# A change to a kernel

A Trainium2 kernel in raw Bass. Each change is traced through the code before it is run; then its result is given, and at the end why.

## The inputs

From the reference program:

~~~python
kernel_name = 'mk_adaln_d1_jaxref_r4_9c84b6'
~~~

The reference program's inputs, by name, type and shape:

~~~text
L0_attn_X: float32 [4, 512, 512]
L0_attn_W_in: float32 [1536, 512]
L0_attn_b_in: float32 [1536]
L0_attn_W_out: float32 [512, 512]
L0_attn_b_out: float32 [512]
L0_ffn_gate_w: float32 [64, 512]
L0_ffn_gu_w: float32 [64, 256, 512]
L0_ffn_dp_w: float32 [64, 512, 128]
L0_ffn_sh_gate_w: float32 [128, 512]
L0_ffn_sh_up_w: float32 [128, 512]
L0_ffn_sh_down_w: float32 [512, 128]
L0_ffn_sh_gate1_w: float32 [1, 512]
L0_c: float32 [4, 512]
L0_wmod: float32 [512, 3072]
~~~

## The kernel

This version passes the check below. Parts that the changes do not touch are left out, as marked.

~~~python
from contextlib import ExitStack
import numpy as np
import concourse.bass as bass
from concourse import mybir
ALU = mybir.AluOpType
ACT = mybir.ActivationFunctionType
F32 = mybir.dt.float32
BF16 = mybir.dt.bfloat16
I32 = mybir.dt.int32
U32 = mybir.dt.uint32
P = 128
BATCH = 4
SEQ = 512
D = 512
KC = D // P
TPB = SEQ // P
TOKENS = BATCH * SEQ
TILES = TOKENS // P
# ... lines 19 to 22 left out
INNER = 128
EV = EXPERTS + 1
GU = 2 * INNER
WROW = KC * GU + D
# ... lines 27 to 36 left out
assert AHEAD <= ROUND == PLAN - EXPERT_TILES
DUMMY_COL = EV * SLOT_COLS
BACK = 4
BY_PE = 6
# ... lines 41 to 46 left out
class Tally:
    def __init__(self, sem, start=0):
        self.sem, self.start, self.n = sem, start, 0
    def mark(self, ins):
        ins.then_inc(self.sem, 1)
        self.n += 1
        return self.start + self.n
def build(nc, x_in, w_in, b_col, b_row, w_out, b_out, gates, experts, c_t, w_mod, tables, rope_rows,
# ... lines 55 to 60 left out
    with ctx:
# ... lines 62 to 69 left out
        hT = region[0].rearrange("p (k s) -> p k s", k=KC)
        qT = region[1].rearrange("p (k s) -> p k s", k=KC)
        woa = region[2].rearrange("p (k s) -> p k s", k=KC)
        kv = region[3].rearrange("p (i d) -> p i d", i=TPB)
        kb, vb, rope_t, pool_t = (region[4][:, i * D:(i + 1) * D] for i in range(4))
        rope_q = [region[5][:, D:2 * D], region[5][:, 2 * D:3 * D]]
        shared_out = region[5][:, 3 * D:4 * D]
        shared_w = sb("shared_w", [P, WROW])
        shared_act = sb("shared_act", [P, SEQ])
        shared_inter = sb("shared_inter", [P, SEQ])
        square_junk = shared_act[:, :]
        wqkv = sb("wqkv", [P, KC * 3 * D])
        win = wqkv[:, :].rearrange("p (k e) -> p k e", k=KC)
# ... lines 83 to 90 left out
        h2T = sb("h2T", [P, KC, SEQ])
# ... lines 92 to 112 left out
        stats2 = sb("stats2", [P, TPB, 6])
        mean_var2 = sb("mean_var2", [P, TPB, 2])
# ... lines 115 to 117 left out
        krn = sb("krn", [P, TPB])
# ... lines 119 to 133 left out
        gate_sh = sb("gate_sh", [P, TILES])
# ... lines 135 to 140 left out
        arow = region[5][0:1, 0:D]
# ... lines 142 to 164 left out
        first = [h2T[0:BATCH, 3, :], shared_inter[0:BATCH, :]]
        mod_t = [shared_w[0:BATCH, i * D:(i + 1) * D] for i in range(3)]
        bank = [ctx.enter_context(nc.psum_tensor(f"bank{i}", [P, 512], F32)) for i in range(8)]
# ... lines 168 to 177 left out
        s_modw = sem("s_modw")
# ... lines 179 to 181 left out
        s_prefill = sem("s_prefill")
# ... lines 183 to 185 left out
        s_fill = sem("s_fill")
# ... lines 187 to 190 left out
        s_modr = sem("s_modr")
# ... lines 192 to 195 left out
        s_va = sem("s_va")
        s_vb = sem("s_vb")
# ... lines 198 to 203 left out
        s_res = sem("s_res")
        s_tpA = sem("s_tpA")
        s_hT = sem("s_hT")
        s_kv = sem("s_kv")
        s_kvr = sem("s_kvr")
# ... lines 209 to 213 left out
        s_qT = sem("s_qT")
        s_qro = sem("s_qro")
        s_as = sem("s_as")
        s_ar = sem("s_ar")
        s_arow = sem("s_arow")
        s_woa = sem("s_woa")
        s_o = sem("s_o")
        s_or = sem("s_or")
# ... lines 222 to 227 left out
        s_shi = sem("s_shi")
        s_shd = sem("s_shd")
        s_sht = sem("s_sht")
        s_shx = sem("s_shx")
        s_h2 = sem("s_h2")
        s_tpC = sem("s_tpC")
        s_h2T = sem("s_h2T")
        s_g = sem("s_g")
        s_gate = sem("s_gate")
        s_top = sem("s_top")
# ... lines 238 to 278 left out
        def x_at(g):
            return x[:, bass.ds(g * D, D)]
        def mod_row(m, b):
            return mod_rows[b, m * D:(m + 1) * D].unsqueeze(0).to_broadcast([P, D])
        def apart(eng):
            eng.nop(nofuse=True)
        def finish_h2(eng, b):
            eng.wait_ge(s_rows_b, 32 * (b + 1))
            eng.wait_ge(s_tpC, KC * (b + 1))
            for i in range(TPB):
                eng.tensor_tensor(h2[:, i, :], h2[:, i, :], rows_b[:, 0, :], ALU.mult).then_inc(s_h2m, 1)
                eng.wait_ge(s_h2m, TPB * b + i + 1)
                eng.tensor_tensor(h2[:, i, :], h2[:, i, :], rows_b[:, 1, :], ALU.add).then_inc(s_h2, 1)
# ... lines 292 to 295 left out
        def _(sp):
# ... lines 297 to 306 left out
            sp.dma_start(win[:, :, D:3 * D], w_in[:, :, D:3 * D]).then_inc(s_win[1], 16)
# ... lines 308 to 310 left out
            sp.dma_start(win[:, :, 0:D], w_in[:, :, 0:D]).then_inc(s_win[0], 16)
# ... lines 312 to 321 left out
            def store_rows(half):
                sp.wait_ge(s_modr, half + 1)
                sp.dma_start(mod_rows[:, :].rearrange("b (m d) -> b m d", m=NMOD)[:, 3 * half:3 * half + 3, :],
                             modr[half]).then_inc(s_modw, 16)
                sp.wait_ge(s_modw, 16 * (half + 1))
# ... lines 327 to 336 left out
                sp.dma_start(rows_g[:, b, :], mod_row(5, b)).then_inc(s_rows_g, 16)
            sp.dma_start(shared_w[:, :], experts[0]).then_inc(s_shw, 16)
            sp.wait_ge(s_fill, 3)
            sp.dma_start(slots[:, :].rearrange("(p c) w -> p (c w)", p=P), tbl[:, 0:EXPERTS * SLOT_COLS]).then_inc(s_prefill, 16)
            def next_rows_a(b):
# ... lines 342 to 351 stand in the diff
                sp.dma_start(w_view[b], wtok[:, :, :]).then_inc(s_ww, 16)
                if b + 1 < BATCH:
                    load_rows_b(b + 1)
            def load_w(e):
                slot = (e & (WSLOTS - 1)) * WROW
                sp.dma_start(wqkv[:, bass.ds(slot, WROW)], experts[bass.ds(e, 1)].rearrange("o p w -> (o p) w")).then_inc(s_w, 16)
# ... lines 358 to 368 left out
            with sp.Fori(WSLOTS + 1, EV) as e:
                done = sp.value_load(cum_i[0:1, bass.ds(e - WSLOTS, 1)], min_val=1, max_val=EXPERT_TILES)
                sp.wait_ge(s_d, done)
                apart(sp)
                sp.wait_ge(s_w, 16 * e - 16)
                apart(sp)
# ... lines 375 to 379 left out
            apart(sp)
# ... lines 381 to 393 left out
        def _(pool):
            pool.iota(tbl[:, :], pattern=[[0, DUMMY_COL + 1]], base=PAIRS, channel_multiplier=0).then_inc(s_fill, 1)
            pool.iota(pair[:, :, :], pattern=[[P * TOPK, TILES], [1, TOPK]], base=0, channel_multiplier=TOPK).then_inc(s_fill, 1)
            pool.iota(first_col[:, :], pattern=[[SLOT_COLS, EXPERTS]], base=0, channel_multiplier=0).then_inc(s_fill, 1)
            PRES = 2 * TPB
            def residual(b):
                t = Tally(s_pres, PRES * b)
                for i in range(TPB):
                    g = x_at(b * TPB + i)
                    pool.wait_ge(s_rows_a, 48 * (b + 1))
                    pool.wait_ge(s_xn, TPB * b + i + 1)
                    if i:
                        pool.wait_ge(s_res, TPB * b + i)
                    elif b:
                        pool.wait_ge(s_res, TPB * b)
                    apart(pool)
                    a = t.mark(pool.tensor_tensor(pool_t, xn[:, i, :], rows_a[:, 1, :], ALU.mult))
                    c = t.mark(pool.tensor_tensor(g, g, rows_a[:, 2, :], ALU.add))
                    pool.wait_ge(s_pres, c)
                    apart(pool)
                    pool.tensor_tensor(g, g, pool_t, ALU.add).then_inc(s_res, 1)
            def scatter(b):
                pool.wait_ge(s_place, b + 1)
                for i in range(TPB):
                    for k in range(TOPK):
                        pool.indirect_dma_start(
# ... lines 420 to 434 stand in the diff
            pool.wait_ge(s_ww, 16 * BATCH)
            pool.wait_ge(s_o, TPB * BATCH)
            def gather(t, s):
                if not (isinstance(t, int) and t < ROUND):
                    pool.wait_ge(s_T, t - ROUND + 1)
                    pool.wait_ge(s_wgt, t - ROUND + 1)
                apart(pool)
# ... lines 442 to 445 left out
            def put_rows(t, s):
                pool.wait_ge(s_sid, t + 1)
                pool.wait_ge(s_y, t + 1)
                apart(pool)
# ... lines 450 to 470 left out
        def _(sc):
            sc.wait_ge(s_small, 48)
            sc.activation(silu_c[:, :], cT[:, :], ACT.Silu).then_inc(s_silu, 1)
            def norm1(b):
                sc.wait_ge(s_mv, b + 1)
                if b:
                    sc.wait_ge(s_tpA, KC * b)
                    sc.wait_ge(s_res, TPB * b)
# ... lines 479 to 495 stand in the diff
                    if i == 0 and b >= 2:
                        sc.wait_ge(s_shi, b - 1)
                    if i or b:
                        sc.wait_ge(s_ksq, TPB * b + i)
                    sc.activation(square_junk, kb, ACT.Square, accum_out=ksq[:, i:i + 1]).then_inc(s_ksq, 1)
            def take_q(b, part=range(KC)):
                if b:
                    sc.wait_ge(s_o, TPB * b)
                for c in part:
                    sc.wait_ge(s_q, KC * b + c + 1)
                    sc.activation(qT[:, c, :], bank[4 + c % 2][:, :], ACT.Identity,
                                  bias=bqc[:, c:c + 1]).then_inc(s_qT, 1)
            def norm2(b):
                if b:
                    sc.wait_ge(s_h2w, 16 * b)
                sc.wait_ge(s_mv2, b + 1)
# ... lines 512 to 521 stand in the diff
                                  bias=secondc[:, KC * BATCH + at:KC * BATCH + at + 1]).then_inc(s_h2T, 1)
            def exponents(b):
                if b:
                    sc.wait_ge(s_wt, b)
                sc.wait_ge(s_top, b + 1)
                for i in range(TPB):
                    sc.activation(etop[:, i, :], logit[:, i, 1:EV], ACT.Exp, bias=ntop[:, i:i + 1]).then_inc(s_ex, 1)
                if b:
                    sc.wait_ge(s_gate, b)
                sc.activation(esh[:, :], logit[:, :, 0], ACT.Exp, scale=-1.0).then_inc(s_ex, 1)
            def shared_silu(b):
                sc.wait_ge(s_shg, b + 1)
                if b:
                    sc.wait_ge(s_shi, b)
                sc.wait_ge(s_ksq, TPB * min(b + 2, BATCH))
                sc.activation(shared_act[:, :], bank[2][:, :], ACT.Silu).then_inc(s_shs, 1)
# ... lines 538 to 561 stand in the diff
                    sc.wait_ge(s_G, t - 3)
                sc.activation(h2T[:, s % 4, :], bank[s % 2][:, :], ACT.Copy).then_inc(s_xT, 1)
            def silu(t, s):
                sc.wait_ge(s_G, t + 1)
# ... lines 566 to 591 left out
        def _(ve):
            def step(t, ins):
                ve.wait_ge(t.sem, t.mark(ins))
            t0 = Tally(s_v)
# ... lines 596 to 599 left out
            def one_over_root(t, n, to, last):
# ... lines 601 to 603 left out
                for i in range(3):
                    step(t, ve.scalar_tensor_tensor(out=corr[:, n, :], in0=to, scalar=-0.5, in1=to, op0=ALU.mult, op1=ALU.mult))
                    step(t, ve.tensor_tensor(corr[:, n, :], corr[:, n, :], var[:, n, :], ALU.mult))
                    done = ve.scalar_tensor_tensor(out=to, in0=corr[:, n, :], scalar=1.5, in1=to, op0=ALU.add, op1=ALU.mult)
                    if last is None or i < 2:
# ... lines 609 to 611 left out
            def stats1(b):
                t = Tally(s_vl, (2 * TPB + 12) * b)
                if b:
                    ve.wait_ge(s_xn, TPB * b)
                    ve.wait_ge(s_mv, b)
                for i in range(TPB):
                    a = t.mark(ve.bn_stats(stats[:, i, :], x_at(b * TPB + i)))
                for i in range(TPB):
                    ve.wait_ge(s_vl, a - TPB + 1 + i)
                    apart(ve)
                    c = t.mark(ve.bn_aggr(mean_var[:, i, :], stats[:, i, :]))
                ve.wait_ge(s_vl, c)
                step(t, ve.tensor_scalar(var[:, 0, :], mean_var[:, :, 1], LN_EPS, None, ALU.add))
                one_over_root(t, 0, rstd[:, :], None)
                ve.scalar_tensor_tensor(out=shift[:, :], in0=mean_var[:, :, 0], scalar=-1.0, in1=rstd[:, :],
                                        op0=ALU.mult, op1=ALU.mult).then_inc(s_mv, 1)
            ve.wait_ge(s_x0, 16)
            stats1(0)
# ... lines 630 to 633 left out
            step(t0, ve.tensor_scalar(first[1], mod_bank[1], 1.0, None, ALU.add))
            ve.nop().then_inc(s_first, 1)
            ve.wait_ge(s_modT, 1)
            ve.tensor_copy(firstc[:, :], bank[2][:, 0:2 * KC * BATCH]).then_inc(s_modv, 1)
            def away_from_zero(m, to):
# ... lines 639 to 643 left out
                step(t0, ve.tensor_scalar(mod_t[2], mod_t[0], -1.0, None, ALU.add))
                step(t0, ve.tensor_tensor(to, mod_t[2], mod_t[1], ALU.mult))
            away_from_zero(2, modr[0][:, 0, :])
            step(t0, ve.tensor_tensor(mod_t[0], bout_r, first[0], ALU.add))
            t0.mark(ve.tensor_tensor(modr[0][:, 1, :], modr[0][:, 0, :], first[1], ALU.mult))
            step(t0, ve.tensor_tensor(modr[0][:, 2, :], modr[0][:, 0, :], mod_t[0], ALU.mult))
# ... lines 650 to 660 stand in the diff
                        ve.wait_ge(s_kvp, TPB * b + i)
                    t.mark(ve.tensor_tensor(kb, bank[2][:, :], bias_kv[:, 0, :], ALU.add))
                    ve.wait_ge(s_va, t.start + t.n)
                    ve.nop().then_inc(s_kvr, 1)
                    t.mark(ve.tensor_tensor(rope_t[:, 0:HALF], kb[:, HALF:ROT], ksin[:, i, 0:HALF], ALU.mult))
                    c = t.mark(ve.tensor_tensor(rope_t[:, HALF:ROT], kb[:, 0:HALF], ksin[:, i, HALF:ROT], ALU.mult))
                    ve.wait_ge(s_va, c)
                    step(t, ve.tensor_tensor(kb[:, 0:ROT], kb[:, 0:ROT], kcos[:, i, :], ALU.mult))
                    step(t, ve.tensor_tensor(kb[:, 0:ROT], kb[:, 0:ROT], rope_t[:, 0:ROT], ALU.add))
                    ve.nop().then_inc(s_kro, 1)
                    ve.wait_ge(s_kv, 2 * TPB * b + 2 * i + 2)
                    step(t, ve.tensor_tensor(vb, bank[3][:, :], bias_kv[:, 1, :], ALU.add))
                    ve.nop().then_inc(s_kvr, 1)
# ... lines 674 to 686 stand in the diff
                if b:
                    ve.wait_ge(s_qro, 2 * b)
                t.mark(ve.tensor_tensor(rope_q[0], qT[:, 1, :], qsin[:, :], ALU.mult))
                c = t.mark(ve.tensor_tensor(rope_q[1], qT[:, 0, :], qsin[:, :], ALU.mult))
                ve.wait_ge(s_vq, c)
                t.mark(ve.tensor_tensor(qT[:, 0, :], qT[:, 0, :], qcos[:, :], ALU.mult))
                c = t.mark(ve.tensor_tensor(qT[:, 1, :], qT[:, 1, :], qcos[:, :], ALU.mult))
                ve.wait_ge(s_vq, c)
                ve.tensor_tensor(qT[:, 0, :], qT[:, 0, :], rope_q[0], ALU.subtract).then_inc(s_qro, 1)
                ve.tensor_tensor(qT[:, 1, :], qT[:, 1, :], rope_q[1], ALU.add).then_inc(s_qro, 1)
                assert t.n == VQ - 1, t.n
            def weigh_w_out(b):
                t = Tally(s_vq, VQ * b + VQ - 1)
# ... lines 700 to 706 stand in the diff
                    ve.wait_ge(s_woa, KC * b)
                step(t, ve.tensor_copy(asum[:, :], bank[6][:, 0:KC]))
                if b:
                    ve.wait_ge(s_o, TPB * b)
                for k in range(KC):
                    ve.scalar_tensor_tensor(out=woa[:, k, :], in0=wo[:, k, :], scalar=asum[:, k:k + 1],
                                            in1=rows_a[:, 0, :], op0=ALU.mult, op1=ALU.mult).then_inc(s_woa, 1)
            VD = 5 + TPB
            def places(b):
                t = Tally(s_vd, VD * b)
                flat = lambda a: a[:, :, :].rearrange("p i e -> p (i e)")
                ve.wait_ge(s_rk, TPB * (b + 1))
                ve.wait_ge(s_fill, 3)
                step(t, ve.tensor_copy(rank_i[:, :, :], bank[6][:, 8:8 + TPB * EV].rearrange("p (i e) -> p i e", e=EV)[:, :, 1:EV]))
                ve.nop().then_inc(s_rd, 1)
                t.mark(ve.tensor_scalar(flat(rank_p), flat(rank_i), P - 1, 10, ALU.bitwise_and, ALU.logical_shift_left))
                step(t, ve.tensor_scalar(flat(rank_c), flat(rank_i), 7, None, ALU.logical_shift_right))
                step(t, ve.tensor_tensor(flat(rank_c), flat(rank_c), flat(rank_p), ALU.bitwise_or))
                step(t, ve.tensor_tensor(rank_c[:, :, :], rank_c[:, :, :],
                                         first_col[:, :].unsqueeze(1).to_broadcast([P, TPB, EXPERTS]), ALU.bitwise_or))
                ve.scalar_tensor_tensor(out=key[:, :, :], in0=rank_c[:, :, :], scalar=1.0, in1=mask[:, :, 1:EV],
                                        op0=ALU.add, op1=ALU.mult).then_inc(s_key, 1)
                ve.wait_ge(s_key, b + 1)
                for i in range(TPB):
                    c = t.mark(ve.max(ktop[:, i, :], key[:, i, :]))
                if b >= 2:
                    ve.wait_ge(s_scat[b % 2], 16 * TOPK * TPB * (b // 2))
                ve.wait_ge(s_vd, c)
                ve.tensor_scalar(place[b % 2][:, :, :], ktop[:, :, :], -1.0, None, ALU.add).then_inc(s_place, 1)
                assert t.n == VD, t.n
            def weights(b):
                t = Tally(s_vw, (TPB + 2) * b)
                ve.wait_ge(s_ex, (TPB + 1) * (b + 1))
                if b:
                    ve.wait_ge(s_ww, 16 * b)
                for i in range(TPB):
                    t.mark(ve.scalar_tensor_tensor(out=wtok[:, i, :], in0=etop[:, i, :], scalar=1.0, in1=mask[:, i, 1:EV],
                                                   op0=ALU.mult, op1=ALU.mult, accum_out=esum[:, i:i + 1]))
                step(t, ve.tensor_scalar(sh1[:, :], esh[:, :], 1.0, None, ALU.add))
                ve.reciprocal(gate_sh[:, b * TPB:(b + 1) * TPB], sh1[:, :]).then_inc(s_gate, 1)
                step(t, ve.reciprocal(rsum[:, :], esum[:, :]))
# ... lines 748 to 772 stand in the diff
                if b:
                    ve.wait_ge(s_rk, TPB * b)
                    ve.wait_ge(s_ex, (TPB + 1) * b)
                    ve.wait_ge(s_wt, b)
                step(t, ve.tensor_copy(seen[:, 0, :], seen[:, TPB, :]))
                ve.wait_ge(s_g, TPB * (b + 1))
                step(t, ve.tensor_copy(logit[:, :, :].rearrange("p i e -> p (i e)"), bank[7][:, 0:TPB * EV]))
                apart(ve)
                for i in range(TPB):
                    c = t.mark(ve.max(topv[:, i, :], logit[:, i, 1:EV]))
                ve.wait_ge(s_vc, c)
                ve.tensor_scalar(ntop[:, :], topv[:, :, 0], -1.0, None, ALU.mult).then_inc(s_top, 1)
                for i in range(TPB):
                    t.mark(ve.match_replace(replaced[:, i, :], topv[:, i, :], logit[:, i, 1:EV], NEG))
                ve.wait_ge(s_vc, t.start + t.n)
                step(t, ve.tensor_tensor(mask[:, :, 1:EV], replaced[:, :, :], logit[:, :, 1:EV], ALU.not_equal))
                for i in range(TPB):
                    step(t, ve.tensor_tensor(seen[:, i + 1, :], seen[:, i, :], mask[:, i, :], ALU.add))
                    ve.nop().then_inc(s_mask, 1)
                assert t.n == VC, t.n
            def shared_inner(b):
# ... lines 794 to 796 left out
                ve.tensor_tensor(shared_inter[:, :], bank[3][:, :], shared_act[:, :], ALU.mult).then_inc(s_shi, 1)
            def shared_sum(b, tiles=range(TPB)):
                ve.wait_ge(s_rows_g, 16 * BATCH)
                for i in tiles:
                    g = b * TPB + i
# ... lines 802 to 813 stand in the diff
            t0.mark(ve.tensor_scalar(modr[1][:, 0, :], mod_bank[4], 1.0, None, ALU.add))
            step(t0, ve.tensor_copy(modr[1][:, 1, :], mod_bank[3]))
            ve.nop().then_inc(s_modr, 1)
            ve.wait_ge(s_late, 16 * 4)
            rope_queries(0)
# ... lines 819 to 849 stand in the diff
            step(t0, ve.tensor_copy(count_i[:, :], bank[6][0:EV, 0:1]))
            step(t0, ve.tensor_scalar(count_f[:, :], count_i[:, :], float(P - 1), None, ALU.add))
            step(t0, ve.tensor_copy(count_i[:, :], count_f[:, :]))
            step(t0, ve.tensor_scalar(tiles_i[:, :], count_i[:, :], 7, None, ALU.logical_shift_right))
# ... lines 854 to 856 left out
            step(t0, ve.tensor_scalar(col_step[:, :], tiles_f[:, :], -1.0, float(SLOT_COLS), ALU.mult, ALU.add))
# ... lines 858 to 861 left out
            step(t0, ve.tensor_scalar(rounds_f[:, :], bank[6][0:1, 8 + EV - 1:8 + EV], -1.0, None, ALU.add))
# ... lines 863 to 866 left out
            t0.mark(ve.tensor_tensor(plan_f[:, 0, :], bank[7][0:1, 0:PLAN], const[0:1, C_FLAT:C_FLAT + PLAN], ALU.add))
# ... lines 868 to 877 left out
            def gated(t, s):
# ... lines 879 to 882 left out
                ve.scalar_tensor_tensor(out=inter[s % 2], in0=bank[2 + s % 2][:, INNER:GU],
# ... lines 884 to 904 left out
            shared_sum(BATCH - 1)
# ... lines 906 to 918 left out
            tf = Tally(s_fm)
            for g in range(TILES):
                part = back[g % BACK]
                ve.wait_ge(s_fl[g % BACK][1], 16 * (g // BACK + 1))
                step(tf, ve.tensor_tensor(part[:, 6, :], part[:, 6, :], part[:, 7, :], ALU.add))
                ve.wait_ge(s_ft, g + 1)
                step(tf, ve.tensor_tensor(part[:, 6, :], part[:, 6, :], bank[g % BACK][:, :], ALU.add))
                step(tf, ve.tensor_tensor(part[:, 6, :], part[:, 6, :], rows_g[:, g // TPB, :], ALU.mult))
                ve.tensor_tensor(x_at(g), x_at(g), part[:, 6, :], ALU.add).then_inc(s_fo, 1)
        @block.tensor
        def _(pe):
            pe.wait_ge(s_silu, 1)
            def modulate(m):
                pe.wait_ge(s_wmod[m], 16)
                for k in range(KC):
                    mm = pe.matmul(mod_bank[m], silu_c[:, k * BATCH:(k + 1) * BATCH], wmod[m][:, k, :],
                                   start=(k == 0), stop=(k == KC - 1))
                mm.then_inc(s_mod, 1)
            modulate(0)
            modulate(1)
            pe.wait_ge(s_first, 1)
            pe.wait_ge(s_const, 16)
            for m in range(2):
                for c in range(KC):
# ... lines 943 to 952 stand in the diff
                        pe.wait_ge(s_hT, KC * b)
                    if c >= 2:
                        pe.wait_ge(s_hT, KC * b + c - 1)
                    for i in range(TPB):
                        if c == 0:
# ... lines 958 to 975 stand in the diff
                        pe.wait_ge(s_or, TPB * b)
                    if c >= 2:
                        pe.wait_ge(s_qT, KC * b + c - 1)
                    for k in range(KC):
                        mm = pe.matmul(bank[4 + c % 2][:, :], win[:, k, c * P:(c + 1) * P], hT[:, k, :],
                                       start=(k == 0), stop=(k == KC - 1))
                    mm.then_inc(s_q, 1)
# ... lines 983 to 991 stand in the diff
                pe.wait_ge(s_cst, 2)
                if b:
                    pe.wait_ge(s_woa, KC * b)
                if b >= 2:
                    pe.wait_ge(s_rd, b - 1)
# ... lines 997 to 1023 stand in the diff
                        mm = pe.transpose(bank[c % 2][:, i * P:(i + 1) * P], h2[:, i, c * P:(c + 1) * P], ident)
                    mm.then_inc(s_tpC, 1)
            def score(b):
# ... lines 1027 to 1032 stand in the diff
                                       start=(k == 0), stop=(k == KC - 1))
                    mm.then_inc(s_g, 1)
            def shared_gate_up(b, halves=range(2)):
# ... lines 1036 to 1042 stand in the diff
                        mm = pe.matmul(bank[2 + j][:, :], shared_w[:, at:at + INNER], h2T[:, k, :],
                                       start=(k == 0), stop=(k == KC - 1))
                if j == 1:
# ... lines 1046 to 1063 stand in the diff
                    pe.wait_ge(s_mask, TPB * b + i + 1)
                    o = bank[6][:, 8 + i * EV:8 + (i + 1) * EV]
                    pe.matmul(o, tri_bf[:, :], mask[:, i, :], start=True, stop=False)
                    pe.matmul(o, ones_bf[:, :], seen[:, i, :], start=False, stop=True).then_inc(s_rk, 1)
            turn_h(0)
            modulate(2)
            pe.wait_ge(s_win[1], 16)
            keys_values(0)
# ... lines 1072 to 1076 left out
            pe.wait_ge(s_modr, 2)
            for m in range(2):
                for c in range(KC):
                    at = (m * KC + c) * BATCH
                    mm = pe.transpose(bank[0][:, at:at + BATCH], modr[1][:, m, c * P:(c + 1) * P], ident[0:BATCH, 0:BATCH])
# ... lines 1082 to 1113 stand in the diff
            pe.matmul(bank[6][0:EV, 1:2], const[0:EV, C_TRI65:C_TRI65 + EV], tiles_f[:, :], start=True, stop=True)
            pe.matmul(bank[6][0:1, 8:8 + EV], tiles_f[:, :], const[0:EV, C_TRI65:C_TRI65 + EV],
                      start=True, stop=True).then_inc(s_cum, 1)
            pe.wait_ge(s_past, 1)
            pe.matmul(bank[7][0:1, 0:PLAN], col_step[:, :], past[:, :], start=True, stop=True)
            pe.matmul(bank[7][0:1, 256:256 + PLAN], ones1[0:EV, :], past[:, :], start=True, stop=True).then_inc(s_flat, 1)
            shared_down(BATCH - 1)
            def turn(t, r, s):
# ... lines 1122 to 1124 left out
                for k in range(KC):
                    mm = pe.transpose(bank[s % 2][:, k * P:(k + 1) * P], xg[s][:, k * P:(k + 1) * P], ident)
                mm.then_inc(s_T, 1)
            def gate_up(t, s, w):
                for k in range(KC):
                    mm = pe.matmul(bank[2 + s % 2][:, 0:GU], xT[s % 4][:, k, :], wqkv[:, bass.ds(w + k * GU, GU)],
                                   start=(k == 0), stop=(k == KC - 1))
                mm.then_inc(s_G, 1)
            def down(t, s, w):
# ... lines 1134 to 1136 left out
                pe.matmul(bank[4 + s % 2][:, :], iT[s % 2], wqkv[:, bass.ds(w + KC * GU, D)],
# ... lines 1138 to 1143 left out
            def expert_of(t):
                e = pe.value_load(plan[0:1, 1, bass.ds(t, 1)], min_val=1, max_val=EXPERTS)
                return (e & (WSLOTS - 1)) * WROW, e * 16
# ... lines 1147 to 1175 left out
            for g in range(TILES):
                if g >= BACK:
                    pe.wait_ge(s_fo, g - BACK + 1)
                for k in range(BY_PE):
                    if k % (TOPK // 2) == 0:
                        pe.wait_ge(s_fl[g % BACK][k // (TOPK // 2)], 16 * (g // BACK + 1))
                    mm = pe.matmul(bank[g % BACK][:, :], ident, back[g % BACK][:, k, :], start=(k == 0), stop=(k == BY_PE - 1))
                mm.then_inc(s_ft, 1)
# ... lines 1184 to 1197 left out
def _layout(i):
# ... lines 1199 to 1207 left out
    gu = gu.transpose(0, 2, 1).reshape(EV, KC, P, GU).transpose(0, 2, 1, 3).reshape(EV, P, KC * GU)
# ... lines 1209 to 1231 left out
~~~

## The check

Each version is built for the chip and then run in the instruction-level simulator with its race detector on. The run must end, and the outputs must be finite and agree with the reference within bounds. A version can fail by a data race, a semaphore race, a deadlock, NaN or inf, wrong values, a read of memory that it has not written, or a refusal by the build. The simulator fills memory that was never written with NaN and refuses most reads of bytes that still belong to an earlier tile.

## Change 1, to the kernel above

~~~diff
--- before.py
+++ after.py
@@ -342,10 +342,9 @@
                 sp.wait_ge(s_woa, KC * b)
                 sp.wait_ge(s_res, TPB * b)
                 load_rows_a(b)
-            next_rows_a(1)
             for b in range(BATCH):
-                if b + 2 < BATCH:
-                    next_rows_a(b + 2)
+                if b + 1 < BATCH:
+                    next_rows_a(b + 1)
                 sp.wait_ge(s_h2, TPB * (b + 1))
                 sp.dma_start(h2_view[b], h2[:, :, :]).then_inc(s_h2w, 16)
                 sp.wait_ge(s_wt, b + 1)
@@ -420,15 +419,14 @@
                             out=slots[:, :], out_offset=bass.IndirectOffsetOnAxis(ap=place[b % 2][:, i, k:k + 1], axis=0),
                             in_=pair[:, b * TPB + i, k:k + 1], in_offset=None).then_inc(s_scat[b % 2], 16)
             residual(0)
-            residual(1)
-            pool.wait_ge(s_prefill, 16)
-            pool.wait_ge(s_fill, 3)
             for b in range(BATCH):
-                if b < BATCH - 1:
+                if b + 1 < BATCH:
+                    residual(b + 1)
                     finish_h2(pool, b)
+                if b == 0:
+                    pool.wait_ge(s_prefill, 16)
+                    pool.wait_ge(s_fill, 3)
                 scatter(b)
-                if b + 2 < BATCH:
-                    residual(b + 2)
             pool.wait_ge(s_tbl[0], 16)
             pool.wait_ge(s_plan, 2)
             pool.wait_ge(s_h2w, 16 * BATCH)
@@ -479,17 +477,17 @@
                 for i in range(TPB):
                     sc.activation(xn[:, i, :], x_at(b * TPB + i), ACT.Identity, bias=shift[:, i:i + 1],
                                   scale=rstd[:, i:i + 1]).then_inc(s_xn, 1)
-            def turned_h(b):
+            def turned_h(b, part=range(KC)):
                 sc.wait_ge(s_modv, 1)
                 if b:
                     sc.wait_ge(s_q, KC * b)
-                for c in range(KC):
+                for c in part:
                     sc.wait_ge(s_tpA, KC * b + c + 1)
                     at = c * BATCH + b
                     sc.activation(hT[:, c, :], bank[c % 2][:, :], ACT.Identity, bias=firstc[:, at:at + 1],
                                   scale=firstc[:, KC * BATCH + at:KC * BATCH + at + 1]).then_inc(s_hT, 1)
-            def key_norms(b):
-                for i in range(TPB):
+            def key_norms(b, tiles=range(TPB)):
+                for i in tiles:
                     sc.wait_ge(s_kro, TPB * b + i + 1)
                     if i == 0 and b:
                         sc.wait_ge(s_rn, b)
@@ -512,10 +510,12 @@
                 for i in range(TPB):
                     sc.activation(h2[:, i, :], x_at(b * TPB + i), ACT.Identity, bias=shift2[:, i:i + 1],
                                   scale=rstd2[:, i:i + 1]).then_inc(s_xn2, 1)
-            def turned_h2(b):
+            def turned_h2(b, part=range(KC)):
                 if b:
                     sc.wait_ge(s_shg, b)
-                for c in range(KC):
+                else:
+                    sc.wait_ge(s_modw, 32)
+                for c in part:
                     sc.wait_ge(s_tpC, KC * b + c + 1)
                     at = c * BATCH + b
                     sc.activation(h2T[:, c, :], bank[c % 2][:, :], ACT.Identity, scale=secondc[:, at:at + 1],
@@ -538,24 +538,28 @@
             norm1(0)
             turned_h(0)
             key_norms(0)
+            take_q(0)
             norm1(1)
-            take_q(0)
             turned_h(1)
-            key_norms(1)
             for b in range(BATCH):
-                if b + 1 < BATCH:
-                    take_q(b + 1, range(0, 1))
                 norm2(b)
                 if b + 1 < BATCH:
-                    take_q(b + 1, range(1, KC))
+                    key_norms(b + 1, range(0, 1))
+                    turned_h2(b, range(0, 2))
+                    key_norms(b + 1, range(1, 2))
+                    turned_h2(b, range(2, KC))
+                    exponents(b)
+                    key_norms(b + 1, range(2, TPB))
+                    take_q(b + 1)
+                else:
+                    turned_h2(b)
+                    exponents(b)
                 if b + 2 < BATCH:
                     norm1(b + 2)
-                turned_h2(b)
-                exponents(b)
+                    turned_h(b + 2, range(0, 2))
                 shared_silu(b)
                 if b + 2 < BATCH:
-                    turned_h(b + 2)
-                    key_norms(b + 2)
+                    turned_h(b + 2, range(2, KC))
             def take_x(t, s):
                 sc.wait_ge(s_T, t + 1)
                 if not (isinstance(t, int) and t < 4):
@@ -650,11 +654,9 @@
             ve.nop().then_inc(s_modr, 1)
             VA = TPB * 6 + 11
             VQ = 4 + 1
-            def keys_values(b, between=None):
-                t = Tally(s_va, VA * b)
-                for i in range(TPB):
-                    if i and between is not None:
-                        between(i)
+            def keys_values(b, tiles=range(TPB)):
+                for i in tiles:
+                    t = Tally(s_va, VA * b + 6 * i)
                     ve.wait_ge(s_kv, 2 * TPB * b + 2 * i + 1)
                     if i or b:
                         ve.wait_ge(s_ksq, TPB * b + i)
@@ -674,13 +676,15 @@
                     if i == 0 and b:
                         ve.wait_ge(s_as, b)
                     ve.tensor_tensor(kv[:, i, :], kb, vb, ALU.mult).then_inc(s_kvp, 1)
+            def key_roots(b):
+                t = Tally(s_va, VA * b + 6 * TPB)
                 ve.wait_ge(s_ksq, TPB * (b + 1))
                 step(t, ve.tensor_scalar(var[:, 2, :], ksq[:, :], 1e-24, None, ALU.max))
                 if b:
                     ve.wait_ge(s_rn, b)
                     ve.wait_ge(s_ar, b)
                 one_over_root(t, 2, krn[:, :], s_rn)
-                assert t.n == VA, t.n
+                assert t.n == VA - 6 * TPB, t.n
             def rope_queries(b):
                 t = Tally(s_vq, VQ * b)
                 ve.wait_ge(s_qT, KC * b + 2)
@@ -700,7 +704,7 @@
                 ve.wait_ge(s_ar, b + 1)
                 if b:
                     ve.wait_ge(s_as, b)
-                ve.tensor_copy(arow[:, :], bank[4][0:1, :]).then_inc(s_arow, 1)
+                ve.tensor_copy(arow[:, :], bank[7][0:1, :]).then_inc(s_arow, 1)
                 ve.wait_ge(s_as, b + 1)
                 ve.wait_ge(s_rows_a, 48 * (b + 1))
                 if b:
@@ -748,25 +752,26 @@
                 ve.tensor_tensor(wtok[:, :, :], wtok[:, :, :], rsum[:, :].unsqueeze(2).to_broadcast([P, TPB, EXPERTS]),
                                  ALU.mult).then_inc(s_wt, 1)
             VB = 3 * TPB + 12
-            def add_x(b):
-                t = Tally(s_vb, VB * b)
+            def add_x(b, i):
+                t = Tally(s_vb, VB * b + 3 * i)
                 if b:
                     ve.wait_ge(s_mv2, b)
                     ve.wait_ge(s_xn2, TPB * b)
-                for i in range(TPB):
-                    g = x_at(b * TPB + i)
-                    ve.wait_ge(s_o, TPB * b + i + 1)
-                    ve.wait_ge(s_res, TPB * b + i + 1)
-                    step(t, ve.tensor_tensor(g, bank[4 + i % 2][:, :], g, ALU.add))
-                    ve.nop().then_inc(s_or, 1)
-                    step(t, ve.bn_stats(stats2[:, i, :], g))
-                    apart(ve)
-                    step(t, ve.bn_aggr(mean_var2[:, i, :], stats2[:, i, :]))
+                g = x_at(b * TPB + i)
+                ve.wait_ge(s_o, TPB * b + i + 1)
+                ve.wait_ge(s_res, TPB * b + i + 1)
+                step(t, ve.tensor_tensor(g, bank[4 + i % 2][:, :], g, ALU.add))
+                ve.nop().then_inc(s_or, 1)
+                step(t, ve.bn_stats(stats2[:, i, :], g))
+                apart(ve)
+                step(t, ve.bn_aggr(mean_var2[:, i, :], stats2[:, i, :]))
+            def roots2(b):
+                t = Tally(s_vb, VB * b + 3 * TPB)
                 step(t, ve.tensor_scalar(var[:, 1, :], mean_var2[:, :, 1], LN_EPS, None, ALU.add))
                 one_over_root(t, 1, rstd2[:, :], None)
                 ve.scalar_tensor_tensor(out=shift2[:, :], in0=mean_var2[:, :, 0], scalar=-1.0,
                                         in1=rstd2[:, :], op0=ALU.mult, op1=ALU.mult).then_inc(s_mv2, 1)
-                assert t.n == VB
+                assert t.n == VB - 3 * TPB
             VC = 3 + 3 * TPB
             def choose(b):
                 t = Tally(s_vc, VC * b)
@@ -802,12 +807,13 @@
                     ve.wait_ge(s_shd, g + 1)
                     if g:
                         ve.wait_ge(s_shx, g)
-                    ve.scalar_tensor_tensor(out=shared_out, in0=bank[4 + i % 2][:, :], scalar=gate_sh[:, g:g + 1],
+                    ve.scalar_tensor_tensor(out=shared_out, in0=bank[2 + i % 2][:, :], scalar=gate_sh[:, g:g + 1],
                                             in1=rows_g[:, b, :], op0=ALU.mult, op1=ALU.mult).then_inc(s_sht, 1)
                     ve.wait_ge(s_sht, g + 1)
                     ve.tensor_tensor(x_at(g), x_at(g), shared_out, ALU.add).then_inc(s_shx, 1)
             ve.wait_ge(s_att, 16 * 3)
             keys_values(0)
+            key_roots(0)
             ve.wait_ge(s_x1, 16)
             stats1(1)
             away_from_zero(5, modr[1][:, 2, :])
@@ -819,31 +825,30 @@
             ve.wait_ge(s_modT, 2)
             ve.tensor_copy(secondc[:, :], bank[0][:, 0:2 * KC * BATCH]).then_inc(s_modv, 1)
             weigh_w_out(0)
-            keys_values(1)
             ve.wait_ge(s_xrest, 16 * (BATCH - 2))
             for b in range(BATCH):
-                if b + 2 < BATCH:
-                    stats1(b + 2)
-                add_x(b)
-                if b == BATCH - 1:
-                    shared_sum(b - 1)
+                for i in range(TPB):
+                    add_x(b, i)
+                    if b:
+                        shared_sum(b - 1, range(i, i + 1))
+                roots2(b)
                 if b + 1 < BATCH:
+                    keys_values(b + 1, range(0, 2))
+                    choose(b)
+                    keys_values(b + 1, range(2, 3))
+                    places(b)
+                    keys_values(b + 1, range(3, 4))
+                    key_roots(b + 1)
+                    weights(b)
                     rope_queries(b + 1)
+                    if b + 2 < BATCH:
+                        stats1(b + 2)
                     weigh_w_out(b + 1)
-                choose(b)
-                if b < BATCH - 1:
                     shared_inner(b)
-                places(b)
-                if b + 2 < BATCH:
-                    def between(i, b=b):
-                        if i == 1:
-                            weights(b)
-                        if i >= 2:
-                            shared_sum(b, range(2 * i - 4, 2 * i - 2))
-                    keys_values(b + 2, between)
                 else:
+                    choose(b)
+                    places(b)
                     weights(b)
-                if b == BATCH - 1:
                     shared_inner(b)
                     finish_h2(ve, b)
             ve.wait_ge(s_cnt, 1)
@@ -943,10 +948,8 @@
                     at = (m * KC + c) * BATCH
                     mm = pe.transpose(bank[2][:, at:at + BATCH], first[m][:, c * P:(c + 1) * P], ident[0:BATCH, 0:BATCH])
             mm.then_inc(s_modT, 1)
-            def turn_h(b, between=None):
-                for c in range(KC):
-                    if c == 2 and between is not None:
-                        turn_sums(between)
+            def turn_h(b, part=range(KC)):
+                for c in part:
                     if c < 2 and b >= 2:
                         pe.wait_ge(s_h2T, KC * (b - 1))
                     if c < 2 and b:
@@ -958,18 +961,17 @@
                             pe.wait_ge(s_xn, TPB * b + i + 1)
                         mm = pe.transpose(bank[c % 2][:, i * P:(i + 1) * P], xn[:, i, c * P:(c + 1) * P], ident)
                     mm.then_inc(s_tpA, 1)
-            def keys_values(b, tiles=range(TPB)):
+            def keys_values(b, *groups):
                 pe.wait_ge(s_hT, KC * (b + 1))
                 if b >= 2:
-                    pe.wait_ge(s_shi, b - 1)
-                for i in tiles:
-                    for j in range(2):
-                        if i or b:
-                            pe.wait_ge(s_kvr, 2 * TPB * b + 2 * (i - 1) + j + 1)
-                        for k in range(KC):
-                            mm = pe.matmul(bank[2 + j][:, :], hT[:, k, i * P:(i + 1) * P],
-                                           win[:, k, (j + 1) * D:(j + 2) * D], start=(k == 0), stop=(k == KC - 1))
-                        mm.then_inc(s_kv, 1)
+                    pe.wait_ge(s_sht, TPB * (b - 1))
+                for i, j in groups or [(i, j) for i in range(TPB) for j in range(2)]:
+                    if i or b:
+                        pe.wait_ge(s_kvr, 2 * TPB * b + 2 * (i - 1) + j + 1)
+                    for k in range(KC):
+                        mm = pe.matmul(bank[2 + j][:, :], hT[:, k, i * P:(i + 1) * P],
+                                       win[:, k, (j + 1) * D:(j + 2) * D], start=(k == 0), stop=(k == KC - 1))
+                    mm.then_inc(s_kv, 1)
             def queries(b):
                 for c in range(KC):
                     if c < 2 and b:
@@ -983,9 +985,10 @@
             def sum_keys(b):
                 pe.wait_ge(s_rn, b + 1)
                 pe.wait_ge(s_kvp, TPB * (b + 1))
-                pe.wait_ge(s_qT, KC * (b + 1))
-                for i in range(TPB):
-                    mm = pe.matmul(bank[4][0:1, :], krn[:, i:i + 1], kv[:, i, :], start=(i == 0), stop=(i == TPB - 1))
+                if b:
+                    pe.wait_ge(s_top, b)
+                for i in range(TPB):
+                    mm = pe.matmul(bank[7][0:1, :], krn[:, i:i + 1], kv[:, i, :], start=(i == 0), stop=(i == TPB - 1))
                 mm.then_inc(s_ar, 1)
             def turn_sums(b):
                 pe.wait_ge(s_arow, b + 1)
@@ -997,27 +1000,23 @@
                 for c in range(KC):
                     mm = pe.matmul(bank[6][:, c:c + 1], arow[:, c * P:(c + 1) * P], ones1[0:1, :], start=True, stop=True)
                 mm.then_inc(s_as, 1)
-            def project(b):
-                pe.wait_ge(s_qT, KC * (b + 1))
-                pe.wait_ge(s_qro, 2 * (b + 1))
-                pe.wait_ge(s_woa, KC * (b + 1))
-                if 1 <= b < BATCH - 1:
-                    pe.wait_ge(s_sht, TPB * b)
-                for i in range(TPB):
-                    if i >= 2:
-                        pe.wait_ge(s_or, TPB * b + i - 1)
-                    for k in range(KC):
-                        mm = pe.matmul(bank[4 + i % 2][:, :], qT[:, k, i * P:(i + 1) * P], woa[:, k, :],
-                                       start=(k == 0), stop=(k == KC - 1))
-                    mm.then_inc(s_o, 1)
-            def turn_h2(b):
+            def project(b, i):
+                if i == 0:
+                    pe.wait_ge(s_qT, KC * (b + 1))
+                    pe.wait_ge(s_qro, 2 * (b + 1))
+                    pe.wait_ge(s_woa, KC * (b + 1))
+                if i >= 2:
+                    pe.wait_ge(s_or, TPB * b + i - 1)
+                for k in range(KC):
+                    mm = pe.matmul(bank[4 + i % 2][:, :], qT[:, k, i * P:(i + 1) * P], woa[:, k, :],
+                                   start=(k == 0), stop=(k == KC - 1))
+                mm.then_inc(s_o, 1)
+            def turn_h2(b, part=range(KC)):
                 pe.wait_ge(s_xn2, TPB * (b + 1))
                 pe.wait_ge(s_hT, KC * min(b + 2, BATCH))
                 if b:
                     pe.wait_ge(s_h2T, KC * b)
-                for c in range(KC):
-                    if c == 2 and b + 1 < BATCH:
-                        turn_sums(b + 1)
+                for c in part:
                     if c >= 2:
                         pe.wait_ge(s_h2T, KC * b + c - 1)
                     for i in range(TPB):
@@ -1027,6 +1026,7 @@
                 pe.wait_ge(s_h2T, KC * (b + 1))
                 if b:
                     pe.wait_ge(s_top, b)
+                pe.wait_ge(s_arow, b + 1)
                 for i in range(TPB):
                     for k in range(KC):
                         mm = pe.matmul(bank[7][:, i * EV:(i + 1) * EV], h2T[:, k, i * P:(i + 1) * P], gate_w[:, k, :],
@@ -1036,7 +1036,7 @@
                 pe.wait_ge(s_shw, 16)
                 pe.wait_ge(s_kvr, 2 * TPB * min(b + 2, BATCH))
                 if b:
-                    pe.wait_ge(s_shi, b)
+                    pe.wait_ge(s_sht, TPB * b)
                 for j in halves:
                     for k in range(KC):
                         at = k * GU + j * INNER
@@ -1046,18 +1046,13 @@
                     mm.then_inc(s_shg, 1)
             def shared_down(b, tiles=range(TPB)):
                 pe.wait_ge(s_shi, b + 1)
-                if b < BATCH - 2:
-                    pe.wait_ge(s_qT, KC * (b + 2))
-                    pe.wait_ge(s_arow, b + 2)
-                else:
-                    pe.wait_ge(s_or, TPB * BATCH)
                 for i in tiles:
-                    if TPB * b + i >= 2:
+                    if i >= 2:
                         pe.wait_ge(s_sht, TPB * b + i - 1)
-                    pe.matmul(bank[4 + i % 2][:, :], shared_inter[:, i * P:(i + 1) * P], shared_w[:, KC * GU:WROW],
+                    pe.matmul(bank[2 + i % 2][:, :], shared_inter[:, i * P:(i + 1) * P], shared_w[:, KC * GU:WROW],
                               start=True, stop=True).then_inc(s_shd, 1)
             def rank(b):
-                pe.wait_ge(s_woa, KC * min(b + 2, BATCH))
+                pe.wait_ge(s_woa, KC * (b + 1))
                 if b:
                     pe.wait_ge(s_rd, b)
                 for i in range(TPB):
@@ -1082,32 +1077,41 @@
             mm.then_inc(s_modT, 1)
             sum_keys(0)
             pe.wait_ge(s_modv, 2)
-            turn_h(1, 0)
-            keys_values(1)
+            turn_h(1, range(0, 2))
+            turn_sums(0)
+            turn_h(1, range(2, KC))
             pe.wait_ge(s_late, 16 * 4)
             pe.wait_ge(s_cst, 5)
             for b in range(BATCH):
-                project(b)
-                if b + 1 < BATCH:
+                for i in range(TPB):
+                    project(b, i)
+                    if b:
+                        shared_down(b - 1, range(i, i + 1))
+                if b == BATCH - 1:
+                    turn_h2(b)
+                    score(b)
+                    shared_gate_up(b, range(0, 1))
+                    rank(b)
+                    shared_gate_up(b, range(1, 2))
+                else:
+                    keys_values(b + 1, (0, 0), (0, 1), (1, 0))
+                    turn_h2(b, range(0, 2))
+                    keys_values(b + 1, (1, 1))
+                    turn_h2(b, range(2, KC))
+                    keys_values(b + 1, (2, 0))
+                    score(b)
+                    keys_values(b + 1, (2, 1), (3, 0))
+                    rank(b)
+                    keys_values(b + 1, (3, 1))
                     queries(b + 1)
                     sum_keys(b + 1)
-                else:
-                    shared_down(b - 1)
-                turn_h2(b)
-                score(b)
-                if b < BATCH - 1:
-                    shared_gate_up(b)
-                if b + 2 < BATCH:
-                    turn_h(b + 2)
-                if b == BATCH - 1:
                     shared_gate_up(b, range(0, 1))
-                rank(b)
-                if b == BATCH - 1:
+                    turn_sums(b + 1)
+                    if b + 2 < BATCH:
+                        turn_h(b + 2, range(0, 2))
                     shared_gate_up(b, range(1, 2))
-                if b + 2 < BATCH:
-                    keys_values(b + 2, range(0, 2))
-                    shared_down(b)
-                    keys_values(b + 2, range(2, TPB))
+                    if b + 2 < BATCH:
+                        turn_h(b + 2, range(2, KC))
             pe.wait_ge(s_rd, BATCH)
             pe.matmul(bank[6][0:EV, 0:1], seen[:, TPB, :], ones_bf[:, 0:1], start=True, stop=True).then_inc(s_cnt, 1)
             pe.wait_ge(s_ntile, 1)
~~~

### Trace

1. Hunks in order.
- SP: `next_rows_a(1)` goes; `next_rows_a(b + 1)` heads each trip (rows_a).
- Pool: `residual(b + 1)` runs before `finish_h2(b)`; the `s_prefill`/`s_fill` waits move.
- ScalarE: `turned_h`, `key_norms` and `turned_h2` take parts; trip order changes; new `s_modw` wait.
- VectorE: `keys_values` splits off `key_roots`, `add_x` splits off `roots2`; arow reads bank 7; `shared_sum` reads banks 2/3; trip order changes.
- TensorE: parts and groups; `sum_keys` writes bank 7; `shared_down` writes banks 2/3; waits on `s_sht`, `s_arow` and `s_woa` change.

2. rows_a. `next_rows_a(1)` waits `s_woa` 4 and `s_res` 4, so both readers of batch 0 rows are done. Pool's `residual(1)` wants `s_rows_a` 96, `s_xn` 8 and `s_res`. At SP trip 1, `next_rows_a(2)` wants `s_woa` 8 and `s_res` 8; weigh_w_out(1) runs in VectorE trip 0 and residual(1) in Pool trip 0. The last, rows 3, wants 12 and 12, available the same way. No cycle.

3. Tallies. One `keys_values` tile marks 1 + 2 + 2 + 1 = 6 on `s_va`, so `VA * b + 6 * i` fits and `key_roots` starts at 24 with 11 left. `add_x` marks 3 per tile and `roots2` has 12 left of VB = 24. All waits on these remain cumulative on one engine.

4. Deadlock, trip 0. TensorE groups for batch 1 raise `s_kv` to 9, 10, 11. Group (1,0) wants `s_kvr` 9, from VectorE tile 0. VectorE tile 1 wants `s_ksq` 5, which `key_norms(1, range(0, 1))` gives after norm2(0). Its v half wants `s_kv` 12, group (1,1), which follows `turn_h2(0, range(0, 2))`; that needs `s_xn2` 4, after `roots2(0)`. Group (2,0) wants `s_kvr` 11, tile 1's k half. Then score(0) feeds choose(0).
VectorE tile 2 wants `s_kv` 13 and `s_ksq` 6, both earlier. Group (3,0) wants 13, tile 2; rank(0) follows, and places(0) wants `s_rk` 4. Tile 3 wants `s_ksq` 7, after `exponents(0)`, which needs only `s_top` 1. No cycle.

5. Rest of the trip. `rope_queries(1)` wants `s_qT` 6; take_q(1) needs queries(1), whose banks 4/5 are released by `s_or` 4. `turn_sums(1)` wants `s_arow` 2, from weigh_w_out(1) after stats1(2); stats1(2) needs `s_xn` 8. `turn_h(2, range(0, 2))` wants `s_xn` 12, and norm1(2) has `s_mv` 3 and `s_res` 8. The second half of gate/up precedes `turn_h(2, range(2, KC))`, matching ScalarE's shared_silu(0) between the two parts of turned_h(2). Trips 1 and 2 repeat with counts shifted, trip 2 without the `b + 2` work; trip 3 drops batch 4. Ordered.

6. Does bank 7 collide? sum_keys(b+1) waits `s_top` b+1, set after choose(b) copied the logits. score(b+1) waits `s_arow` b+2, set after the arow copy. For sum_keys(0), the printed `mod_bank` reads precede `s_modr` 2, awaited earlier on TensorE. Closed.

7. Bank 6. rank(b) now waits `s_woa` 4(b+1), which follows the asum copy. turn_sums(b+1) follows `s_arow` b+2, and VectorE issues that after `places(b)` stepped through its rank copy. Closed by VectorE's waited order.

8. Scratch. `square_junk` is shared_act: key_norms(2) waits `s_shi` 1, and shared_silu(b) waits `s_ksq` 4·min(b+2, 4). h2T's first write now waits `s_modw` 32, and later ones wait `s_shg`. x of batch 0 is rewritten by shared_sum(0) after add_x(1, 0) waited `s_xn2` 4. shared_inter is rewritten by shared_inner(1) only after all `s_shd` of batch 0 were awaited.

9. Banks 2/3 inside the loop. shared_down(0, 0) waits `s_shi` 1, after both silu and product reads. Tiles 2 and 3 wait `s_sht` for the tile two earlier. keys_values(2) waits `s_sht` 4, and shared_gate_up(1) waits `s_sht` 4 as well. Within the loop every reuse has a wait.

10. Banks 2/3 after the loop. `shared_down(BATCH - 1)` writes tiles 12..15 alternately to banks 2 and 3. Its last wait is `s_sht` 12 + 3 - 1 = 14, so the reads for tiles 14 (bank 2) and 15 (bank 3) are unwaited when it ends. Next on TensorE come the expert tiles: `gate_up` starts `pe.matmul(bank[2 + s % 2][:, 0:GU], ...)` with no wait in its body. Does something else order it behind those reads?

11. Candidates. gate_up reads xT, which ScalarE makes from `s_T`; that comes from TensorE's turn, fed by Pool's gather. The gather's printed preamble waits are `s_tbl`, `s_plan`, `s_h2w`, `s_ww` and `s_o`; none is raised by `shared_sum(BATCH - 1)`, which stands in VectorE's stream after the printed planning steps. So the printed chain leads to gate_up(0) without passing `s_sht` 15.
With the old banks 4/5 the next writer was `down`, which consumes iT, downstream of VectorE's `gated`. If gated is issued after shared_sum, the data dependence itself ordered that reuse. gate_up is upstream of gated and gets no such protection from it.

12. Lines 1122 to 1124, 1147 to 1175 and 442 to 445 are left out and could hold a wait on `s_sht` or `s_shx`; the diff does not touch them. On the printed lines, gate_up(0) may write bank 2 while VectorE reads tile 14's product there, and gate_up(1) may write bank 3 under tile 15. The Trainium skill's PSUM page says TensorE writing a bank × quadrant while VectorE reads it raises a collision and is not arbitrated.

13. Weighing. Counts, deadlock and in-loop reuse all close. The exposed place is the move of the last shared_down to banks 2/3, where the printed waits end at `s_sht` 14 and the next writer is gate_up. A race detector would meet this on any schedule unless an unseen line waits. The forecast is a data race on banks 2/3 between shared_sum(3) and the first expert tiles, held with moderate confidence because the call sites are unseen.

Verdict before the run: it fails with a data race (chance of passing: 45 in 100).

### Result

The version passed the check. It also gave the right result on a Trainium2 chip.

## Why change 1 passed

A near version failed with a data race:

~~~text
RaceCondition: Single-core race (core 0)
WRITE(h2T) without proper synchronization with prior op READ(h2T) that updates s_modw to 32, but this WRITE only waited on s_modw >= 16. The prior op is SDMA packets on HWDGE queue of SP (qSPDynamicHW) engines 0,1,2,3 (#27 on engine 0).
Prior Instruction I-82 :  SP DMACopy wait:S[s_modr]>=2 out=[dt.float32@mod_rows_set+1536:[[3072, 4], [1, 1536]]] in=[dt.float32@h2T_set:[[2048, 4], [1, 1536]]] queue=qSPDynamicHW mode=Copy oob_is_err=True cce_op=AluOpType.bypass single_packet=False ant_dge_precooked=True  update:S[s_modw]+=16
[cut]
~~~

From that version to this one:

~~~diff
--- before.py
+++ after.py
@@ -514,4 +514,6 @@
                 if b:
                     sc.wait_ge(s_shg, b)
+                else:
+                    sc.wait_ge(s_modw, 32)
                 for c in part:
                     sc.wait_ge(s_tpC, KC * b + c + 1)
@@ -1051,5 +1053,5 @@
                               start=True, stop=True).then_inc(s_shd, 1)
             def rank(b):
-                pe.wait_ge(s_woa, KC * min(b + 2, BATCH))
+                pe.wait_ge(s_woa, KC * (b + 1))
                 if b:
                     pe.wait_ge(s_rd, b)
~~~

The place most easily broken is the first write of h2T by `turned_h2(0)`. The message shows DMA I-82 (`wait:S[s_modr]>=2`) reading `h2T_set`, 4 partitions × 1536 elements, as the source of the second store_rows; `turned_h2(0)` overwrites chunks of h2T. The rule, taken from the message, is that the write must be ordered after `s_modw` 32, by a wait of its own engine or through other engines' waits; the near version had reached only 16.

In the earlier kernel `norm1(2)` preceded `turned_h2(0)`. Its `s_res` 8 needs `residual(1)`, whose `s_rows_a` 96 needs `next_rows_a(1)`; store_rows(1) apparently precedes that on SP, and it ends with a wait on `s_modw` 32 (its call is not printed). Change 1 moves `norm1(b + 2)` behind `turned_h2`, so `sc.wait_ge(s_modw, 32)` must restore the order. The two stores add 16 each, so 32 means both have landed.

The second differing line removes a cycle read from the code, which the near run does not report: with `KC * min(b + 2, BATCH)`, `rank(0)` needs `s_woa` 8, from `weigh_w_out(1)`. VectorE issues that after `places(0)`, which waits `s_rk` 4 from `rank(0)`. With `KC * (b + 1)`, `rank(0)` needs 4.

The trace in hindsight. Step 13 went wrong. Step 10's count is right: the last wait of `shared_down(BATCH - 1)` is `s_sht` 14, leaving tiles 14 and 15. Step 11 keeps to the printed chain; step 13 then took the absence of a printed wait before `gate_up` for an absence of order, although step 12 had listed the unseen places. The passing check means that no such unordered access was reported; the line that supplies the order is not printed. The chip's correct result is separate evidence.

Step 8 named the real place in one clause, "h2T's first write now waits `s_modw` 32", without asking what the wait replaces. The printed `norm1(b + 2)`, moved behind `turned_h2` in the ScalarE loop, with its `s_res` wait, showed what order was lost.

Of the new `s_woa` count, step 7 checked only that it covers the asum copy. It missed that the old count would close a cycle through `places(0)`, which the printed VectorE and TensorE orders show.

To carry over. When a reordering moves a call behind a write, list the waits that the call carried, and check that each order they gave, including one on a DMA still reading the buffer, is restored. Recheck kept waits for counts that now come from work issued after the waiter.
